# A change to a kernel

A Trainium2 kernel in raw Bass. Each change is traced through the code before it is run; then its result is given, and at the end why.

## The reference

~~~python
import numpy as np
import jax
import jax.numpy as jnp
def _softmax(x, axis=-1):
    return jax.nn.softmax(x, axis=axis)
def _gelu(x):
    return jax.nn.gelu(x, approximate=True)
def _silu(x):
    return jax.nn.silu(x)
def _sigmoid(x):
    return jax.nn.sigmoid(x)
def _layernorm(x, axis=-1, eps=1e-05):
    m = jnp.mean(x, axis=axis, keepdims=True)
    v = jnp.var(x, axis=axis, keepdims=True)
    return (x - m) / jnp.sqrt(v + eps)
def _scatter_add(tgt, idx, src, axis=0):
    return tgt.at[idx].add(src)
def _segment_sum(src, seg, n):
    return jax.ops.segment_sum(src, seg, n)
kernel_name = 'mk_cond_resid_d1_seqx_r4_7cbe75'
def setup_inputs(seed: int=0):
    np.random.seed(seed)
    _w = jnp.asarray
    def _rec_inputs():
        import jax
        import jax.numpy as jnp
        _rk = jax.random.key(seed)
        x = 7.22e-05 + 1 * jax.random.normal(jax.random.fold_in(_rk, 1), (32, 256, 256), jnp.float32)
        _lenS = 256 - jax.random.randint(jax.random.fold_in(_rk, 7), (32,), 0, max(1, 256 // 4) + 1, jnp.int32)
        _lenS2 = 256 - jax.random.randint(jax.random.fold_in(_rk, 8), (32,), 0, max(1, 256 // 4) + 1, jnp.int32)
        cond_8 = jax.random.uniform(jax.random.fold_in(_rk, 11), (32, 8), jnp.float32, 0.0, 0.999837)
        return (x, cond_8)
    x, cond_8 = _rec_inputs()
    def _L0_cond_setup():
        import jax, jax.numpy as jnp
        import numpy as np
        key = jax.random.key(seed)
        k1, k2, k3, k4, k5 = jax.random.split(key, 5)
        B, N, T, O, G = (32, 64, 256, 256, 8)
        x = jax.random.normal(k1, (B, N, T), dtype=jnp.float32)
        y = jax.random.uniform(k2, (B, G), dtype=jnp.float32)
        weight = jax.random.normal(k3, (G, O, T), dtype=jnp.float32) * (1.0 / np.sqrt(T))
        mask = jax.random.uniform(k4, (O, T), dtype=jnp.float32)
        bias = jax.random.normal(k5, (O,), dtype=jnp.float32)
        return {'x': x, 'y': y, 'weight': weight, 'mask': mask, 'bias': bias}
    _L0_cond_all = _L0_cond_setup()
    _L0_cond_in = {k: v for k, v in _L0_cond_all.items() if k in ('weight', 'mask', 'bias')}
    del _L0_cond_all
    return {'x': x, 'cond_8': cond_8, 'L0_cond_weight': _L0_cond_in['weight'], 'L0_cond_mask': _L0_cond_in['mask'], 'L0_cond_bias': _L0_cond_in['bias']}
def reference(x, cond_8, L0_cond_weight, L0_cond_mask, L0_cond_bias):
    import jax
    import jax.numpy as jnp
    def _L0_cond_ref(x, y, weight, mask, bias):
        import jax, jax.numpy as jnp
        import numpy as np
        masked_w = weight * mask[None, :, :]
        w_bot = jnp.einsum('bg,got->bot', y, masked_w)
        return jnp.einsum('bnt,bot->bno', x, w_bot) + bias
    x = x + _L0_cond_ref(x, cond_8, L0_cond_weight, L0_cond_mask, L0_cond_bias)
    return x
_drawn_inputs = setup_inputs
def setup_inputs(seed=0):
    import zlib
    import numpy as np
    out = dict(_drawn_inputs(seed))
    spreads = {}
    factors = {}
    for name, (base, spread) in spreads.items():
        noise = np.random.default_rng([zlib.crc32(name.encode()), seed]).standard_normal(out[name].shape)
        drawn = base * np.exp(spread * noise) if base else spread * noise
        out[name] = jnp.asarray(drawn.astype(out[name].dtype))
    for name, factor in factors.items():
        out[name] = (out[name] * factor).astype(out[name].dtype)
    return out
~~~

## The kernel

This version passes the check below.

~~~python
from contextlib import ExitStack
import concourse.bass as bass
from concourse import mybir
P = 128
F32 = mybir.dt.float32
F32R = mybir.dt.float32r
ALU = mybir.AluOpType
ACT = mybir.ActivationFunctionType
AX_X = mybir.AxisListType.X
BANK = 512
XS = 4
CH = 2
def conditional_residual(nc, x, cond, weight, mask, bias, out):
    B, N, T = x.shape
    G, O, _ = weight.shape
    R = P // G
    Q = O // R
    KC = T // P
    J = N // P
    PAIRS = B // 2
    CHUNKS = Q // CH
    GEN = CHUNKS * KC
    LOADS = 16 * (1 + G) * (CHUNKS // XS)
    PAIR = 2 * J * T
    assert O == N == T and B * R == BANK and CH * BANK == PAIR == KC * BANK and J * O == BANK
    assert PAIRS % XS == 0 and CHUNKS % XS == 0
    x_dram = x.rearrange("(i b) (p j) t -> i p b (j t)", b=2, j=J)
    out_dram = out.rearrange("(i b) (p j) o -> i p b (j o)", b=2, j=J)
    weight_dram = weight.rearrange("g (r q) t -> (g r) (q t)", q=Q)
    mask_dram = mask.rearrange("(r q) t -> r (q t)", q=Q)
    with ExitStack() as ctx:
        def sb(name, shape, dt=F32):
            return ctx.enter_context(nc.sbuf_tensor(name, shape, dt))
        def psum(name, shape):
            return ctx.enter_context(nc.psum_tensor(name, shape, F32))
        def sem(name):
            return ctx.enter_context(nc.semaphore(name))
        w_hi = sb("w_hi", [P, KC, B, Q, R], F32R)
        w_lo = sb("w_lo", [P, KC, B, Q, R], F32R)
        mw_hi = sb("mw_hi", [P, 2, CH, T], F32R)
        mw_lo = sb("mw_lo", [P, 2, CH, T], F32R)
        y_hi = sb("y_hi", [P, B, R], F32R)
        y_lo = sb("y_lo", [P, B, R], F32R)
        x_ring = sb("x_ring", [P, XS, PAIR])
        out_ring = sb("out_ring", [P, XS, PAIR])
        xt_hi = sb("xt_hi", [P, XS, KC, 2, J, P], F32R)
        xt_lo = sb("xt_lo", [P, XS, KC, 2, J, P], F32R)
        bias_rows = sb("bias_rows", [P, O])
        ident = sb("ident", [P, P])
        cond_rows = sb("cond_rows", [B, G])
        cond_wide = sb("cond_wide", [B, G, R])
        diag = sb("diag", [P, R])
        yt_hi = sb("yt_hi", [P, B], F32R)
        yt_lo = sb("yt_lo", [P, B])
        transposes = psum("transposes", [P, 2, PAIR])
        products = psum("products", [P, 2, PAIR])
        cond_loaded = sem("cond_loaded")
        bias_loaded = sem("bias_loaded")
        ident_zeroed = sem("ident_zeroed")
        ident_ready = sem("ident_ready")
        cond_widened = sem("cond_widened")
        yt_ready = sem("yt_ready")
        yt_hi_ready = sem("yt_hi_ready")
        y_parts_ready = sem("y_parts_ready")
        y_ready = sem("y_ready")
        slot_moved = [sem(f"slot_moved{s}") for s in range(XS)]
        masked = sem("masked")
        mw_hi_ready = sem("mw_hi_ready")
        mw_lo_ready = sem("mw_lo_ready")
        x_loaded = [sem(f"x_loaded{s}") for s in range(XS)]
        transposed = sem("transposed")
        xt_hi_ready = sem("xt_hi_ready")
        xt_lo_ready = sem("xt_lo_ready")
        x_biased = sem("x_biased")
        products_ready = sem("products_ready")
        w_hi_ready = sem("w_hi_ready")
        evacuated = sem("evacuated")
        block = ctx.enter_context(nc.Block())
        def stage(slot):
            whole = out_ring[:, slot, :].rearrange("p (w f) -> p w f", w=2)
            return whole[:, 0, :], whole[:, 1, :]
        @block.sync
        def _(sp):
            def load_chunk(c):
                raw, masks = stage(c % XS)
                if c >= XS:
                    sp.wait_ge(mw_lo_ready, c - XS + 1)
                cols = slice(c * CH * T, (c + 1) * CH * T)
                sp.dma_start(raw, weight_dram[:, cols]).then_inc(slot_moved[c % XS], 16)
                for g in range(G):
                    sp.dma_start(masks[g * R:(g + 1) * R, :], mask_dram[:, cols]).then_inc(slot_moved[c % XS], 16)
            def load_pair(i, slot):
                sp.dma_start(x_ring[:, slot, :].rearrange("p (b f) -> p b f", b=2),
                             x_dram[i]).then_inc(x_loaded[slot], 16)
            sp.dma_start(cond_rows[:], cond).then_inc(cond_loaded, 16)
            load_chunk(0)
            load_chunk(1)
            load_pair(0, 0)
            load_chunk(2)
            load_pair(1, 1)
            sp.dma_start(bias_rows[:], bias.rearrange("(a o) -> a o", a=1).broadcast_to([P, O])).then_inc(bias_loaded, 16)
            load_chunk(3)
            for c in range(XS, CHUNKS):
                load_chunk(c)
            load_pair(2, 2)
            load_pair(3, 3)
            def finish_pair(r, s, more):
                i = r * XS + s
                sp.wait_ge(evacuated, GEN + i + 1)
                sp.dma_start(out_dram[i], out_ring[:, s, :].rearrange("p (b f) -> p b f", b=2)).then_inc(slot_moved[s], 16)
                if more:
                    load_pair(i + XS, s)
            with sp.Fori(0, PAIRS // XS - 1) as r:
                for s in range(XS):
                    finish_pair(r, s, True)
            for s in range(XS):
                finish_pair(PAIRS // XS - 1, s, False)
            for s in range(XS):
                sp.wait_ge(slot_moved[s], LOADS + 16 * (PAIRS // XS))
        @block.gpsimd
        def _(pool):
            nc.gpsimd.memset(ident[:], 0.0).then_inc(ident_zeroed, 1)
            pool.wait_ge(ident_zeroed, 1)
            nc.gpsimd.affine_select(out=ident[:], in_=ident[:], compare_op=ALU.not_equal, fill=1.0, base=0,
                                    pattern=[[-1, P]], channel_multiplier=1).then_inc(ident_ready, 1)
            def mask_chunk(c):
                raw, masks = stage(c % XS)
                pool.wait_ge(slot_moved[c % XS], 16 * (1 + G) * (c // XS + 1))
                nc.gpsimd.tensor_tensor(raw, raw, masks, ALU.mult).then_inc(masked, 1)
            def low_chunk(c):
                raw, _ = stage(c % XS)
                pool.wait_ge(mw_hi_ready, c + 1)
                if c >= 2:
                    pool.wait_ge(products_ready, KC * (c - 1))
                nc.gpsimd.tensor_tensor(mw_lo[:, c % 2].rearrange("p q t -> p (q t)"), raw,
                                        mw_hi[:, c % 2].rearrange("p q t -> p (q t)").bitcast(F32),
                                        ALU.subtract).then_inc(mw_lo_ready, 1)
            mask_chunk(0)
            for c in range(CHUNKS):
                if c + 1 < CHUNKS:
                    mask_chunk(c + 1)
                low_chunk(c)
            pool.wait_ge(bias_loaded, 16)
            def add_bias(r, s):
                pool.wait_ge(transposed, r * XS + s + 1)
                rows = x_ring[:, s, :].rearrange("p (a o) -> p a o", o=O)
                nc.gpsimd.tensor_tensor(rows, rows, bias_rows[:].unsqueeze(1).broadcast_to([P, 2 * J, O]),
                                        ALU.add).then_inc(x_biased, 1)
            with pool.Fori(0, PAIRS // XS) as r:
                for s in range(XS):
                    add_bias(r, s)
        @block.tensor
        def _(pe):
            def transpose_pair(i, s, landed):
                pe.wait_ge(x_loaded[s % XS], landed)
                if not isinstance(i, int) or i >= 2:
                    pe.wait_ge(xt_lo_ready, i - 1)
                for k in range(KC):
                    for b in range(2):
                        for j in range(J):
                            src = x_ring[:, s % XS, :].rearrange("p (b j t) -> p b j t", b=2, j=J)
                            dst = transposes[:, s % 2, :].rearrange("p (k b j n) -> p k b j n", k=KC, b=2, j=J)
                            last = nc.tensor.transpose(dst[:, k, b, j, :], src[:, b, j, k * P:(k + 1) * P], ident[:])
                last.then_inc(transposed, 1)
            def weigh_chunk(c):
                pe.wait_ge(mw_hi_ready, c + 1)
                pe.wait_ge(mw_lo_ready, c + 1)
                for k in range(KC):
                    if c >= 1:
                        pe.wait_ge(evacuated, KC * (c - 1) + k + 1)
                    for q in range(CH):
                        high = mw_hi[:, c % 2, q, k * P:(k + 1) * P]
                        low = mw_lo[:, c % 2, q, k * P:(k + 1) * P]
                        dst = products[:, k, q * BANK:(q + 1) * BANK]
                        ym, yl = (y[:].rearrange("p b r -> p (b r)") for y in (y_hi, y_lo))
                        nc.tensor.matmul(dst, high, ym, start=True, stop=False)
                        nc.tensor.matmul(dst, high, yl, start=False, stop=False)
                        last = nc.tensor.matmul(dst, low, ym, start=False, stop=True)
                    last.then_inc(products_ready, 1)
            def multiply_pair(i, s):
                pe.wait_ge(xt_lo_ready, i + 1)
                pe.wait_ge(evacuated, GEN + i - 1)
                for b in range(2):
                    for j in range(J):
                        dst = products[:, s % 2, (b * J + j) * O:(b * J + j + 1) * O]
                        for k in range(KC):
                            high, low = xt_hi[:, s, k, b, j, :], xt_lo[:, s, k, b, j, :]
                            wh, wl = (w[:, k, 2 * i + b].rearrange("p q r -> p (q r)") for w in (w_hi, w_lo))
                            nc.tensor.matmul(dst, high, wh, start=(k == 0), stop=False)
                            nc.tensor.matmul(dst, high, wl, start=False, stop=False)
                            last = nc.tensor.matmul(dst, low, wh, start=False, stop=(k == KC - 1))
                last.then_inc(products_ready, 1)
            pe.wait_ge(ident_ready, 1)
            pe.wait_ge(cond_widened, 1)
            nc.tensor.transpose(transposes[:, 1, 0:B], cond_wide[:].rearrange("b g r -> b (g r)"),
                                ident[0:B, 0:B]).then_inc(yt_ready, 1)
            pe.wait_ge(y_ready, 2)
            weigh_chunk(0)
            weigh_chunk(1)
            transpose_pair(0, 0, 16)
            weigh_chunk(2)
            transpose_pair(1, 1, 16)
            for c in range(3, CHUNKS):
                weigh_chunk(c)
            pe.wait_ge(evacuated, GEN)
            with pe.Fori(0, PAIRS // XS - 1) as r:
                for s in range(XS):
                    i = r * XS + s
                    transpose_pair(i + 2, s + 2, 16 * (r + (s + 2) // XS + 1))
                    multiply_pair(i, s)
            r = PAIRS // XS - 1
            for s in range(XS):
                i = r * XS + s
                if i + 2 < PAIRS:
                    transpose_pair(i + 2, s + 2, 16 * (r + 1))
                multiply_pair(i, s)
        @block.scalar
        def _(act):
            act.wait_ge(yt_ready, 1)
            nc.scalar.copy(yt_hi[:], transposes[:, 1, 0:B]).then_inc(yt_hi_ready, 1)
            def high_chunk(c):
                raw, _ = stage(c % XS)
                act.wait_ge(masked, c + 1)
                if c >= 2:
                    act.wait_ge(products_ready, KC * (c - 1))
                nc.scalar.copy(mw_hi[:, c % 2].rearrange("p q t -> p (q t)"), raw).then_inc(mw_hi_ready, 1)
            def high_weights(c):
                for k in range(KC):
                    act.wait_ge(products_ready, KC * c + k + 1)
                    nc.scalar.copy(w_hi[:, k, :, CH * c:CH * (c + 1), :].rearrange("p b q r -> p q b r"),
                                   products[:, k, :].rearrange("p (q b r) -> p q b r", q=CH, r=R)
                                   ).then_inc(w_hi_ready, 1)
            def high_pair(i, s):
                act.wait_ge(transposed, i + 1)
                if not isinstance(i, int) or i >= XS:
                    act.wait_ge(products_ready, GEN + i - XS + 1)
                nc.scalar.copy(xt_hi[:, s % XS].rearrange("p k b j n -> p (k b j n)"),
                               transposes[:, s % 2, :]).then_inc(xt_hi_ready, 1)
            high_chunk(0)
            high_chunk(1)
            for c in range(CHUNKS):
                high_weights(c)
                if c + 2 < CHUNKS:
                    high_chunk(c + 2)
                if c in (1, 2):
                    high_pair(c - 1, c - 1)
            with act.Fori(0, PAIRS // XS - 1) as r:
                for s in range(XS):
                    high_pair(r * XS + s + 2, s + 2)
            r = PAIRS // XS - 1
            for s in range(XS - 2):
                high_pair(r * XS + s + 2, s + 2)
        @block.vector
        def _(dve):
            dve.wait_ge(cond_loaded, 16)
            nc.vector.tensor_copy(cond_wide[:], cond_rows[:].unsqueeze(2).broadcast_to([B, G, R])).then_inc(cond_widened, 1)
            dve.wait_ge(ident_ready, 1)
            nc.vector.tensor_reduce(diag[:], ident[:].rearrange("p (g r) -> p r g", r=R), axis=AX_X,
                                    op=ALU.add).then_inc(y_parts_ready, 1)
            dve.wait_ge(yt_hi_ready, 1)
            nc.vector.tensor_tensor(yt_lo[:], transposes[:, 1, 0:B], yt_hi[:].bitcast(F32),
                                    ALU.subtract).then_inc(y_parts_ready, 1)
            dve.wait_ge(y_parts_ready, 2)
            for y, yt in ((y_hi, yt_hi[:].bitcast(F32)), (y_lo, yt_lo[:])):
                nc.vector.tensor_tensor(y[:], yt.unsqueeze(2).broadcast_to([P, B, R]),
                                        diag[:].unsqueeze(1).broadcast_to([P, B, R]), ALU.mult).then_inc(y_ready, 1)
            def low_weights(c):
                for k in range(KC):
                    dve.wait_ge(w_hi_ready, KC * c + k + 1)
                    high, low = (w[:, k, :, CH * c:CH * (c + 1), :].rearrange("p b q r -> p q b r") for w in (w_hi, w_lo))
                    nc.vector.tensor_tensor(low, products[:, k, :].rearrange("p (q b r) -> p q b r", q=CH, r=R),
                                            high.bitcast(F32), ALU.subtract).then_inc(evacuated, 1)
            def low_pair(i, s):
                dve.wait_ge(xt_hi_ready, i + 1)
                high, low = (xt[:, s % XS].rearrange("p k b j n -> p (k b j n)") for xt in (xt_hi, xt_lo))
                nc.vector.tensor_tensor(low, transposes[:, s % 2, :], high.bitcast(F32),
                                        ALU.subtract).then_inc(xt_lo_ready, 1)
            def finish_pair(r, s):
                i = r * XS + s
                dve.wait_ge(products_ready, GEN + i + 1)
                dve.wait_ge(x_biased, i + 1)
                dve.wait_ge(slot_moved[s], LOADS + 16 * r)
                split = {"a": 2 * J, "r": R}
                nc.vector.tensor_tensor(
                    out_ring[:, s, :].rearrange("p (a r q) -> p a r q", **split),
                    products[:, s % 2, :].rearrange("p (a q r) -> p a r q", **split),
                    x_ring[:, s, :].rearrange("p (a r q) -> p a r q", **split), ALU.add).then_inc(evacuated, 1)
            for c in range(CHUNKS):
                low_weights(c)
                if c in (1, 2):
                    low_pair(c - 1, c - 1)
            with dve.Fori(0, PAIRS // XS - 1) as r:
                for s in range(XS):
                    low_pair(r * XS + s + 2, s + 2)
                    finish_pair(r, s)
            r = PAIRS // XS - 1
            for s in range(XS):
                if s + 2 < XS:
                    low_pair(r * XS + s + 2, s + 2)
                finish_pair(r, s)
_INS = ["x", "cond_8", "L0_cond_weight", "L0_cond_mask", "L0_cond_bias"]
def kernel(**inputs):
    import numpy as np
    import concourse.bacc as bacc
    from concourse.bass_utils import run_bass_kernel_spmd
    nc = bacc.Bacc("TRN2", target_bir_lowering=False, num_devices=1)
    arrays, args = {}, []
    for name in _INS:
        a = np.ascontiguousarray(inputs[name])
        arrays[f"in_{name}"] = a
        args.append(nc.dram_tensor(f"in_{name}", a.shape, mybir.dt.from_np(a.dtype), kind="ExternalInput").ap())
    shape = inputs["x"].shape
    out = nc.dram_tensor("out", shape, F32, kind="ExternalOutput").ap()
    conditional_residual(nc, *args, out)
    result = run_bass_kernel_spmd(nc, [arrays], core_ids=[0])
    return result.results[0]["out"]
~~~

## The check

Each version is built for the chip and then run in the instruction-level simulator with its race detector on. The run must end, and the outputs must be finite and agree with the reference within bounds. A version can fail by a data race, a semaphore race, a deadlock, NaN or inf, wrong values, a read of memory that it has not written, or a refusal by the build. The simulator fills memory that was never written with NaN and refuses most reads of bytes that still belong to an earlier tile.

## Change 1, to the kernel above

~~~diff
--- before.py
+++ after.py
@@ -20,7 +20,7 @@
     PAIRS = B // 2
     CHUNKS = Q // CH
     GEN = CHUNKS * KC
-    LOADS = 16 * (1 + G) * (CHUNKS // XS)
+    LOADS = 16 * 2 * (CHUNKS // XS)
     PAIR = 2 * J * T
     assert O == N == T and B * R == BANK and CH * BANK == PAIR == KC * BANK and J * O == BANK
     assert PAIRS % XS == 0 and CHUNKS % XS == 0
@@ -87,34 +87,34 @@
                     sp.wait_ge(mw_lo_ready, c - XS + 1)
                 cols = slice(c * CH * T, (c + 1) * CH * T)
                 sp.dma_start(raw, weight_dram[:, cols]).then_inc(slot_moved[c % XS], 16)
-                for g in range(G):
-                    sp.dma_start(masks[g * R:(g + 1) * R, :], mask_dram[:, cols]).then_inc(slot_moved[c % XS], 16)
+                sp.dma_start(masks.rearrange("(g r) f -> g r f", g=G),
+                             mask_dram[:, cols].unsqueeze(0).broadcast_to([G, R, CH * T])).then_inc(slot_moved[c % XS], 16)
             def load_pair(i, slot):
                 sp.dma_start(x_ring[:, slot, :].rearrange("p (b f) -> p b f", b=2),
                              x_dram[i]).then_inc(x_loaded[slot], 16)
             sp.dma_start(cond_rows[:], cond).then_inc(cond_loaded, 16)
             load_chunk(0)
+            load_pair(0, 0)
             load_chunk(1)
-            load_pair(0, 0)
+            load_pair(1, 1)
             load_chunk(2)
-            load_pair(1, 1)
             sp.dma_start(bias_rows[:], bias.rearrange("(a o) -> a o", a=1).broadcast_to([P, O])).then_inc(bias_loaded, 16)
             load_chunk(3)
             for c in range(XS, CHUNKS):
                 load_chunk(c)
             load_pair(2, 2)
             load_pair(3, 3)
-            def finish_pair(r, s, more):
-                i = r * XS + s
+            def store_pair(i, s):
                 sp.wait_ge(evacuated, GEN + i + 1)
                 sp.dma_start(out_dram[i], out_ring[:, s, :].rearrange("p (b f) -> p b f", b=2)).then_inc(slot_moved[s], 16)
-                if more:
+            with sp.Fori(0, PAIRS // XS - 1) as r:
+                for s in range(XS):
+                    i = r * XS + s
+                    sp.wait_ge(x_biased, i + 1)
                     load_pair(i + XS, s)
-            with sp.Fori(0, PAIRS // XS - 1) as r:
-                for s in range(XS):
-                    finish_pair(r, s, True)
+                    store_pair(i, s)
             for s in range(XS):
-                finish_pair(PAIRS // XS - 1, s, False)
+                store_pair(PAIRS - XS + s, s)
             for s in range(XS):
                 sp.wait_ge(slot_moved[s], LOADS + 16 * (PAIRS // XS))
         @block.gpsimd
@@ -125,7 +125,7 @@
                                     pattern=[[-1, P]], channel_multiplier=1).then_inc(ident_ready, 1)
             def mask_chunk(c):
                 raw, masks = stage(c % XS)
-                pool.wait_ge(slot_moved[c % XS], 16 * (1 + G) * (c // XS + 1))
+                pool.wait_ge(slot_moved[c % XS], 16 * 2 * (c // XS + 1))
                 nc.gpsimd.tensor_tensor(raw, raw, masks, ALU.mult).then_inc(masked, 1)
             def low_chunk(c):
                 raw, _ = stage(c % XS)
@@ -143,8 +143,9 @@
             pool.wait_ge(bias_loaded, 16)
             def add_bias(r, s):
                 pool.wait_ge(transposed, r * XS + s + 1)
-                rows = x_ring[:, s, :].rearrange("p (a o) -> p a o", o=O)
-                nc.gpsimd.tensor_tensor(rows, rows, bias_rows[:].unsqueeze(1).broadcast_to([P, 2 * J, O]),
+                pool.wait_ge(slot_moved[s], LOADS + 16 * r)
+                rows, biased = (ring[:, s, :].rearrange("p (a o) -> p a o", o=O) for ring in (x_ring, out_ring))
+                nc.gpsimd.tensor_tensor(biased, rows, bias_rows[:].unsqueeze(1).broadcast_to([P, 2 * J, O]),
                                         ALU.add).then_inc(x_biased, 1)
             with pool.Fori(0, PAIRS // XS) as r:
                 for s in range(XS):
@@ -195,13 +196,10 @@
             nc.tensor.transpose(transposes[:, 1, 0:B], cond_wide[:].rearrange("b g r -> b (g r)"),
                                 ident[0:B, 0:B]).then_inc(yt_ready, 1)
             pe.wait_ge(y_ready, 2)
-            weigh_chunk(0)
-            weigh_chunk(1)
-            transpose_pair(0, 0, 16)
-            weigh_chunk(2)
-            transpose_pair(1, 1, 16)
-            for c in range(3, CHUNKS):
+            for c in range(CHUNKS):
                 weigh_chunk(c)
+                if c < 2:
+                    transpose_pair(c, c, 16)
             pe.wait_ge(evacuated, GEN)
             with pe.Fori(0, PAIRS // XS - 1) as r:
                 for s in range(XS):
@@ -242,8 +240,8 @@
                 high_weights(c)
                 if c + 2 < CHUNKS:
                     high_chunk(c + 2)
-                if c in (1, 2):
-                    high_pair(c - 1, c - 1)
+                if c < 2:
+                    high_pair(c, c)
             with act.Fori(0, PAIRS // XS - 1) as r:
                 for s in range(XS):
                     high_pair(r * XS + s + 2, s + 2)
@@ -279,16 +277,13 @@
                 i = r * XS + s
                 dve.wait_ge(products_ready, GEN + i + 1)
                 dve.wait_ge(x_biased, i + 1)
-                dve.wait_ge(slot_moved[s], LOADS + 16 * r)
-                split = {"a": 2 * J, "r": R}
-                nc.vector.tensor_tensor(
-                    out_ring[:, s, :].rearrange("p (a r q) -> p a r q", **split),
-                    products[:, s % 2, :].rearrange("p (a q r) -> p a r q", **split),
-                    x_ring[:, s, :].rearrange("p (a r q) -> p a r q", **split), ALU.add).then_inc(evacuated, 1)
+                result = out_ring[:, s, :].rearrange("p (a r q) -> p a r q", r=R, q=Q)
+                nc.vector.tensor_tensor(result, products[:, s % 2, :].rearrange("p (a q r) -> p a r q", r=R, q=Q),
+                                        result, ALU.add).then_inc(evacuated, 1)
             for c in range(CHUNKS):
                 low_weights(c)
-                if c in (1, 2):
-                    low_pair(c - 1, c - 1)
+                if c < 2:
+                    low_pair(c, c)
             with dve.Fori(0, PAIRS // XS - 1) as r:
                 for s in range(XS):
                     low_pair(r * XS + s + 2, s + 2)
~~~

### Trace

**1. The hunks, in order.**
- `LOADS` goes from 16·9·2 = 288 to 16·2·2 = 64.
- `load_chunk`: eight mask DMAs become one. The destination is `masks.rearrange("(g r) f -> g r f", g=G)` and the source is a broadcast; `slot_moved` rises by 32 per chunk.
- The order of the first x and chunk loads changes.
- The SP loop waits on `x_biased`, loads pair i+4, then stores pair i. The tail calls `store_pair(PAIRS - XS + s, s)`.
- `mask_chunk` waits for 32·(c//4+1).
- `add_bias` waits on `slot_moved` and writes `out_ring` instead of `x_ring`.
- PE, ACT and DVE handle pairs 0 and 1 after chunks 0 and 1 instead of 1 and 2.
- DVE `finish_pair` drops its `slot_moved` wait and its `x_ring` read, and adds in place in `out_ring`.

Constants: R=16, Q=16, KC=2, J=2, PAIRS=16, CHUNKS=8, GEN=16, PAIR=1024.

**2. Load counts.** Slot 0 takes chunks 0 and 4. Chunk 0 brings 16+16 = 32, and `mask_chunk(0)` waits for 32. Chunk 4 brings 64, and its wait is 32·2 = 64. Chunk 4 is issued only after `sp.wait_ge(mw_lo_ready, 1)`, which follows Pool's wait for 32. Each wait therefore needs the full counts of both DMAs, and an early completion of a later DMA cannot fill it. `LOADS` = 64 agrees.

**3. Shape of the mask DMA.** `mask_dram[:, cols]` is [16, 512] with row pitch 4096; the broadcast makes it [8, 16, 512] with a step of 0 on g. The destination is [8, 16, 512]. Element (g, r, f) belongs in partition 16g+r, the same placement as `masks[g * R:(g + 1) * R, :]`. No destination element repeats, and a source may repeat.

**4. Partition steps of that destination.** `out_ring` has a row of 4·1024 = 4096 elements. As written, g steps 16 rows and r steps one row, so a non-leading dim walks partitions. The Trainium skill's DMA page warns that such a pattern builds and mis-addresses, because later steps stay inside dim 0's partition. Taken literally, r=1 would land 16 KiB further on in partition 16g, and partitions 16g+1 to 16g+15 would keep no mask.

Does this pattern reach the queue in that form? Here 16 rows × 8 and 1 row × 16 fold exactly into one partition dim of 128 with step one row, in the same element order. The page's example `(k p) f -> p k f` cannot fold. Whether the builder folds it is not in the printed lines. This place stays open and is the main risk.

**5. Reuse of `x_ring`.** SP now does `sp.wait_ge(x_biased, i + 1)` and loads pair i+4 over pair i. Pair i's readers are the PE transposes and Pool's `add_bias`; DVE no longer reads `x_ring`. Pool waits for `transposed` ≥ i+1 before its read, so `x_biased` covers both. Trip i=0 overwrites slot 0 after `x_biased` 1, and the last looping trip, i=11, loads pair 15 after 12. `x_loaded[0]` reaches 32 only from a DMA issued after 16 was consumed.

**6. Pool's first `add_bias` writes to `out_ring`.** `add_bias(0, 0)` waits for `transposed` 1 and `slot_moved[0]` 64. Can chunk 4's raw data still have readers?
- ACT's read is covered by `mw_hi_ready` 5, which Pool waited for in `low_chunk(4)`.
- Pool's own `low_chunk(4)` is covered because `low_chunk(6)` waits for `products_ready` 10, and PE gives that after `mw_lo_ready` 5.
- For slot 1, `low_chunk(7)` waits for 12, which follows `mw_lo_ready` 6.
- For slots 2 and 3, `transposed` 3 and 4 come after PE's `weigh_chunk(7)`, which waited for `mw_lo_ready` 8.

Every old access has a semaphore path to the new write.

**7. Later rounds of `out_ring`.** At r=1, slot 0, Pool waits for 64+16 = 80, the completion of the store of pair 0. That store waited for `evacuated` 17, the DVE write. At r=3 the wait is 112, met by the round 2 store. The final SP wait is 64+64 = 128. A further store on the slot cannot be issued before Pool writes and DVE evacuates, so only the intended increments can meet these waits.

**8. DVE in place.** `dve.wait_ge(x_biased, i + 1)` brings the write by Pool, and through Pool's wait the previous store too, so the removed `slot_moved` wait is carried. Input and output are the identical `p a r q` view with a=4, and each element is read before its own write. One operand is PSUM and the other is SBUF. The result is products + (x + bias), as before. Pool touches only SBUF and waited for `bias_loaded`.

**9. Prologue order.** PE runs weigh 0, transpose 0, weigh 1, transpose 1, weigh 2. ACT runs high weights 0, `high_chunk(2)` (masked 3, products 2), then pair 0; DVE runs low weights 0, then pair 0. Weigh 1 needs `evacuated` 1 and 2, given before DVE's pair 0. Weigh 2 needs `mw_hi_ready` 3, which ACT gives before waiting for the transpose. Pair 1 overwrites `transposes[:, 1, 0:B]` only after `y_ready` 2, past both the ACT and DVE reads. Pair 2 waits for `xt_lo_ready` 1. Banks of `transposes` and `products` stay disjoint.

**10. Cycles in steady state.** SP at i=0 needs `x_biased` 1, which needs Pool to finish chunk work; all chunk loads were issued earlier. Store 0 needs product 0, which follows transpose 2, and pair 2 was loaded before the loop. At i=2, PE transposes pair 4, loaded on SP's first trip. Pool's pair 4 needs store 0, and DVE's pair 0 depends on nothing from pair 4. At the tail, pairs 12 to 15 were loaded at trips 8 to 11, and `store_pair(12..15)` waits for 29 to 32, matching 16 plus 16 evacuations. No cycle appears.

**11. Weighing.** The ring changes close on `x_biased`, `pool.wait_ge(slot_moved[s], LOADS + 16 * r)` and `evacuated`. The riskiest new access is the mask destination of step 4. Its split is exactly foldable into 128 consecutive partitions, and its indices name the right ones, but no printed line shows the folding. If it is not folded, the masks on most partitions stay unfilled or the build refuses. The forecast is a pass, with considerable doubt resting on that one DMA.

Verdict before the run: it passes the check (chance of passing: 62 in 100).

### Result

The version was refused by the build.

~~~text
AssertionError: Cannot rearrange SBTensorHandle or PSumTensorHandle across different partitions
  line 309, in kernel: conditional_residual(nc, *args, out)
  line 82, in conditional_residual: @block.sync
  line 96, in _: load_chunk(0)
  line 90, in load_chunk: sp.dma_start(masks.rearrange("(g r) f -> g r f", g=G),
~~~

## Trying a fix

Steps 4 and 11 named this risk. Failing line 90, `masks.rearrange("(g r) f -> g r f", g=G)`, splits an SBUF partition axis, and the build refuses it. A repair needs partition-only slices; eight mask DMAs plus one weight DMA also make 144 per chunk and `LOADS` 288.

~~~diff
--- before.py
+++ after.py
@@ -21,5 +21,5 @@
     CHUNKS = Q // CH
     GEN = CHUNKS * KC
-    LOADS = 16 * 2 * (CHUNKS // XS)
+    LOADS = 16 * (1 + G) * (CHUNKS // XS)
     PAIR = 2 * J * T
     assert O == N == T and B * R == BANK and CH * BANK == PAIR == KC * BANK and J * O == BANK
@@ -88,6 +88,6 @@
                 cols = slice(c * CH * T, (c + 1) * CH * T)
                 sp.dma_start(raw, weight_dram[:, cols]).then_inc(slot_moved[c % XS], 16)
-                sp.dma_start(masks.rearrange("(g r) f -> g r f", g=G),
-                             mask_dram[:, cols].unsqueeze(0).broadcast_to([G, R, CH * T])).then_inc(slot_moved[c % XS], 16)
+                for g in range(G):
+                    sp.dma_start(masks[g * R:(g + 1) * R, :], mask_dram[:, cols]).then_inc(slot_moved[c % XS], 16)
             def load_pair(i, slot):
                 sp.dma_start(x_ring[:, slot, :].rearrange("p (b f) -> p b f", b=2),
@@ -126,5 +126,5 @@
             def mask_chunk(c):
                 raw, masks = stage(c % XS)
-                pool.wait_ge(slot_moved[c % XS], 16 * 2 * (c // XS + 1))
+                pool.wait_ge(slot_moved[c % XS], 16 * (1 + G) * (c // XS + 1))
                 nc.gpsimd.tensor_tensor(raw, raw, masks, ALU.mult).then_inc(masked, 1)
             def low_chunk(c):
~~~

Each mask copy again has shape [16, 512] on both sides, a form the passing kernel built. Pool waits for 144 and 288, matching nine DMAs per chunk; `add_bias` starts at 288 and the final wait is 352. The new order, the `x_biased` reload and the in-place add through `out_ring` remain, so a race or build fault hidden there is the remaining risk, but the retraced waits cover those accesses. Chance of passing: 90 in 100.

The patched version passed the check.

The run confirms that the patched version builds and passes the simulator's check; it was not run on a chip. The patch cures the fault by removing the refused split, and gives up the merged mask DMA. "A repair needs partition-only slices" says too much: the message bars a rearrange across SBUF partitions and asks for no eight slices. The rest of the change stays, and no run tested its hunks alone.

## Why change 1 failed

The deciding rule is in the message: a rearrange of an `SBTensorHandle` or `PSumTensorHandle`, as the SBUF and PSUM tensors of this raw Bass kernel are, may not go across different partitions. The Trainium skill's DMA page gives a related rule, that an SBUF operand's partitions come from dim 0 alone. Before the change, each mask DMA took a slice of dim 0, so the partition axis stayed whole.

On a chip. The build refuses this version, so no program exists and nothing reaches a chip.

The trace in hindsight. Step 4 reached the right operand and then left it open: "Whether the builder folds it is not in the printed lines." Step 11 named a refusal as possible, yet forecast a pass, with the split called "exactly foldable". Folding could help only a view that has already been made, and the view is what the builder refused. The printed code gave a sign: no other SBUF or PSUM rearrange splits its partition letter (`p` or `b`).

Step 4 was right to cite the DMA page's warning, which says that a view such as `(k p) f -> p k f` builds and mis-addresses. For this split, the message shows that the rearrange is refused before the mask DMA is created; only the loads of `cond_rows` and of chunk 0's weights precede it on SP. Step 3 checked only shapes and element placement, which are correct but do not make the view legal.

The counts in steps 2 and 5 to 10 hold on recount for change 1, for example 64, 80 and 112 for `slot_moved` and 29 to 32 for `evacuated`. In the patched version the three `slot_moved` counts become 288, 304 and 336. None of them could affect the refusal.

To carry over. When several partition-sliced DMAs are merged into one, check that no rearrange splits dim 0 of the SBUF tensor. Where the split must exist, see whether it can stand on the DRAM side, with every other operand put in the same partition order. Otherwise keep the slices, and the semaphore counts that go with them.
